# Software-pipeline timing of the edge-weight PSUM tiles (seeding and matmul steps) in the ordered GNN path

A Trainium2 kernel in Tile, reviewed for correctness before it was run.

## The reference

~~~python
import numpy as np
import jax
import jax.numpy as jnp
def _softmax(x, axis=-1):
    return jax.nn.softmax(x, axis=axis)
def _gelu(x):
    return jax.nn.gelu(x, approximate=True)
def _silu(x):
    return jax.nn.silu(x)
def _sigmoid(x):
    return jax.nn.sigmoid(x)
def _layernorm(x, axis=-1, eps=1e-05):
    m = jnp.mean(x, axis=axis, keepdims=True)
    v = jnp.var(x, axis=axis, keepdims=True)
    return (x - m) / jnp.sqrt(v + eps)
def _scatter_add(tgt, idx, src, axis=0):
    return tgt.at[idx].add(src)
def _segment_sum(src, seg, n):
    return jax.ops.segment_sum(src, seg, n)
kernel_name = 'mk_gnn_resnorm_d1_gnn_r16_c835c6'
def setup_inputs(seed: int=0):
    np.random.seed(seed)
    _w = jnp.asarray
    def _rec_inputs():
        import jax
        import jax.numpy as jnp
        _gk = jax.random.key(seed)
        x = -0.0006008 + 1.001 * jax.random.normal(jax.random.fold_in(_gk, 1), (6250, 256), jnp.float32)
        src = jax.random.randint(jax.random.fold_in(_gk, 2), (100000,), 0, 6250, jnp.int32)
        dst = jnp.minimum((6250 * jax.random.uniform(jax.random.fold_in(_gk, 3), (100000,)) ** 2.0).astype(jnp.int32), 99999)
        _o = jnp.argsort(dst, stable=True)
        src = src[_o]
        dst = dst[_o]
        edge_attr_32 = 0.000398968 + 1.00027 * jax.random.normal(jax.random.fold_in(_gk, 11), (100000, 32), jnp.float32)
        edge_type_3 = jax.random.randint(jax.random.fold_in(_gk, 13), (100000,), 0, 3, jnp.int32)
        return (x, src, dst, edge_attr_32, edge_type_3)
    x, src, dst, edge_attr_32, edge_type_3 = _rec_inputs()
    def _L0_gnn_setup():
        import jax, jax.numpy as jnp
        import numpy as np
        N_NODES = 625
        N_EDGES = 10000
        D = 256
        NUM_REL = 3
        NUM_DISTS = 32
        N_LAYERS = 3
        def _gcn_forward(x, edge_index, edge_type, edge_attr, weights, roots, biases, edge_w, edge_b):
            n = x.shape[0]
            src, dst = (edge_index[0], edge_index[1])
            ew = edge_attr @ edge_w + edge_b
            rel_masks = [(edge_type == i).astype(x.dtype) for i in range(NUM_REL)]
            inv_cnt = [1.0 / jnp.maximum(jax.ops.segment_sum(m, dst, num_segments=n), 1.0) for m in rel_masks]
            for l in range(N_LAYERS):
                residual = x
                msg = jax.nn.relu(x[src] * ew)
                out = jnp.zeros((n, D), dtype=x.dtype)
                for i in range(NUM_REL):
                    h = jax.ops.segment_sum(msg * rel_masks[i][:, None], dst, num_segments=n)
                    h = h * inv_cnt[i][:, None]
                    out = out + h @ weights[l, i]
                out = out + x @ roots[l] + biases[l]
                x = residual + jax.nn.relu(out)
            return x
        key = jax.random.key(seed)
        ks = jax.random.split(key, 12)
        s = 1.0 / np.sqrt(D)
        inp = {'x': jax.random.normal(ks[0], (N_NODES, D), dtype=jnp.float32), 'edge_index': jax.random.randint(ks[1], (2, N_EDGES), 0, N_NODES, dtype=jnp.int32), 'edge_type': jax.random.randint(ks[2], (N_EDGES,), 0, NUM_REL, dtype=jnp.int32), 'edge_attr': jax.random.normal(ks[3], (N_EDGES, NUM_DISTS), dtype=jnp.float32), 'weights': jax.random.normal(ks[4], (N_LAYERS, NUM_REL, D, D), dtype=jnp.float32) * s, 'roots': jax.random.normal(ks[5], (N_LAYERS, D, D), dtype=jnp.float32) * s, 'biases': jax.random.normal(ks[6], (N_LAYERS, D), dtype=jnp.float32) * 0.01, 'edge_w': jax.random.normal(ks[7], (NUM_DISTS, D), dtype=jnp.float32) * (1.0 / np.sqrt(NUM_DISTS)), 'edge_b': jax.random.normal(ks[8], (D,), dtype=jnp.float32) * 0.01}
        return inp
    _L0_gnn_all = _L0_gnn_setup()
    _L0_gnn_in = {k: v for k, v in _L0_gnn_all.items() if k in ('weights', 'roots', 'biases', 'edge_w', 'edge_b')}
    del _L0_gnn_all
    return {'x': x, 'src': src, 'dst': dst, 'edge_attr_32': edge_attr_32, 'edge_type_3': edge_type_3, 'L0_gnn_weights': _L0_gnn_in['weights'], 'L0_gnn_roots': _L0_gnn_in['roots'], 'L0_gnn_biases': _L0_gnn_in['biases'], 'L0_gnn_edge_w': _L0_gnn_in['edge_w'], 'L0_gnn_edge_b': _L0_gnn_in['edge_b']}
def reference(x, src, dst, edge_attr_32, edge_type_3, L0_gnn_weights, L0_gnn_roots, L0_gnn_biases, L0_gnn_edge_w, L0_gnn_edge_b):
    import jax
    import jax.numpy as jnp
    def _L0_gnn_ref(x, edge_index, edge_type, edge_attr, weights, roots, biases, edge_w, edge_b):
        import jax, jax.numpy as jnp
        import numpy as np
        N_NODES = 625
        N_EDGES = 10000
        D = 256
        NUM_REL = 3
        NUM_DISTS = 32
        N_LAYERS = 3
        def _gcn_forward(x, edge_index, edge_type, edge_attr, weights, roots, biases, edge_w, edge_b):
            n = x.shape[0]
            src, dst = (edge_index[0], edge_index[1])
            ew = edge_attr @ edge_w + edge_b
            rel_masks = [(edge_type == i).astype(x.dtype) for i in range(NUM_REL)]
            inv_cnt = [1.0 / jnp.maximum(jax.ops.segment_sum(m, dst, num_segments=n), 1.0) for m in rel_masks]
            for l in range(N_LAYERS):
                residual = x
                msg = jax.nn.relu(x[src] * ew)
                out = jnp.zeros((n, D), dtype=x.dtype)
                for i in range(NUM_REL):
                    h = jax.ops.segment_sum(msg * rel_masks[i][:, None], dst, num_segments=n)
                    h = h * inv_cnt[i][:, None]
                    out = out + h @ weights[l, i]
                out = out + x @ roots[l] + biases[l]
                x = residual + jax.nn.relu(out)
            return x
        return _gcn_forward(x, edge_index, edge_type, edge_attr, weights, roots, biases, edge_w, edge_b)
    edge_index = jnp.stack([src, dst])
    x = _layernorm(x + _L0_gnn_ref(x, edge_index, edge_type_3, edge_attr_32, L0_gnn_weights, L0_gnn_roots, L0_gnn_biases, L0_gnn_edge_w, L0_gnn_edge_b), axis=-1)
    return x
_drawn_inputs = setup_inputs
def setup_inputs(seed=0):
    import zlib
    import numpy as np
    out = dict(_drawn_inputs(seed))
    spreads = {}
    factors = {'L0_gnn_biases': 8.0, 'L0_gnn_edge_b': 8.0}
    for name, (base, spread) in spreads.items():
        noise = np.random.default_rng([zlib.crc32(name.encode()), seed]).standard_normal(out[name].shape)
        drawn = base * np.exp(spread * noise) if base else spread * noise
        out[name] = jnp.asarray(drawn.astype(out[name].dtype))
    for name, factor in factors.items():
        out[name] = (out[name] * factor).astype(out[name].dtype)
    return out
~~~

## The kernel before

This version passed the check below.

Parts that the change does not touch are left out, as marked.

~~~python
from contextlib import ExitStack
import concourse.bass as bass
import concourse.tile as tile
from concourse import mybir
from concourse.masks import make_identity
from concourse._compat import with_exitstack
F32 = mybir.dt.float32
BF = mybir.dt.bfloat16
I32 = mybir.dt.int32
AF = mybir.ActivationFunctionType
ALU = mybir.AluOpType
AX = mybir.AxisListType
PSUM = bass.MemoryType.PSUM
DRAM = bass.MemoryType.DRAM
EPS = 1e-5
def split_edges(n_edges):
    for p in range(128, 0, -1):
        if n_edges % p == 0:
            return p, n_edges // p
@with_exitstack
def general_path(
    ctx: ExitStack,
# ... lines 23 to 34 left out
):
    nc = tc.nc
    P = 128
    N, D = x.shape
    E, A = edge_attr.shape
    L, R = weights.shape[:2]
    NT = (N + P - 1) // P
    NP = NT * P
    K = R * NP
    HI = K // P
    NLAST = N - (NT - 1) * P
    EP, ET = split_edges(E)
    S = P - 1
    T = 4 * ((E // S + 1 + 3) // 4)
    ROWS = T * S + 1
    A1 = A + 1
    W = A + 3
    PAD = float(K + 1)
    DC = D // P
    NB = (R + 1) * DC
    const = ctx.enter_context(tc.tile_pool(name="const", bufs=1))
    dram = ctx.enter_context(tc.tile_pool(name="dram", bufs=1, space=DRAM))
    table = dram.tile([ROWS, W], F32, name="table")
    attr_t = dram.tile([A1, T * P], F32, name="attr_t")
    sums = dram.tile([K, D], F32, name="sums")
    x_mid = [dram.tile([N, D], F32, name=f"x_mid{l}") for l in range(L - 1)]
# ... lines 61 to 63 left out
    def after_all(ins, earlier):
        for e in earlier:
            tc.add_manual_dep(ins.ins, e.ins.name, mybir.DependencyInfo(
                mybir.DependencyClass.Sync, mybir.DependencyReason.DATA))
    ident = const.tile([P, P], F32, name="ident")
    make_identity(nc, ident)
    ident_b = const.tile([P, P], BF, name="ident_b")
    nc.vector.tensor_copy(ident_b, ident)
    iota_f = const.tile([P, P], F32, name="iota_f")
    nc.gpsimd.iota(iota_f, pattern=[[1, P]], base=0, channel_multiplier=0,
                   allow_small_or_imprecise_dtypes=True)
    rel = const.tile([P, P], F32, name="rel")
    nc.gpsimd.iota(rel, pattern=[[1, P]], base=0, channel_multiplier=-1,
                   allow_small_or_imprecise_dtypes=True)
    row_f = const.tile([P, 1], F32, name="row_f")
    nc.gpsimd.iota(row_f, pattern=[[1, 1]], base=0, channel_multiplier=1,
                   allow_small_or_imprecise_dtypes=True)
    before = const.tile([P, P], F32, name="before")
    nc.vector.tensor_scalar(before, rel, 0.0, None, op0=ALU.is_gt)
    after = const.tile([P, P], F32, name="after")
    nc.vector.tensor_scalar(after, rel, 0.0, None, op0=ALU.is_lt)
    shift = const.tile([P, P], F32, name="shift")
    nc.vector.tensor_scalar(shift, rel, 1.0, None, op0=ALU.is_equal)
    ones = const.tile([P, P], F32, name="ones")
    nc.vector.memset(ones, 1.0)
    b_sb = const.tile([1, L, D], F32, name="b_sb")
    nc.scalar.dma_start(b_sb, biases[None, :, :])
    ew_sb = const.tile([A1, D], F32, name="ew_sb")
    nc.scalar.dma_start(ew_sb[:A, :], edge_w)
    nc.scalar.dma_start(ew_sb[A:A1, :], edge_b[None, :])
    x0 = const.tile([P, NT, D], F32, name="x0")
# ... lines 95 to 99 left out
    inv = const.tile([P, HI], F32, name="inv")
    src_i = const.tile([P, T], I32, name="src_i")
    seg = const.tile([P, T], F32, name="seg")
    row_i = const.tile([P, T], I32, name="row_i")
    GA = 8
    with tc.tile_pool(name="keys", bufs=1) as keys, tc.tile_pool(name="hot", bufs=3) as hot, \
            tc.tile_pool(name="hist", bufs=1, space=PSUM) as hist_p:
        zero = keys.tile([P, 2048], F32, name="zero")
# ... lines 108 to 114 left out
        pad = keys.tile([P, W], F32, name="pad")
# ... lines 116 to 121 left out
        dst_i = keys.tile([EP, ET], I32, name="dst_i")
        nc.sync.dma_start(dst_i, dst.rearrange("(p t) -> p t", p=EP))
        typ_i = keys.tile([EP, ET], I32, name="typ_i")
        nc.sync.dma_start(typ_i, edge_type.rearrange("(p t) -> p t", p=EP))
        src_e = keys.tile([EP, ET], I32, name="src_e")
        nc.sync.dma_start(src_e, src.rearrange("(p t) -> p t", p=EP))
        lo_i = keys.tile([EP, ET], I32, name="lo_i")
        nc.vector.tensor_scalar(lo_i, dst_i, P - 1, None, op0=ALU.bitwise_and)
        hi_i = keys.tile([EP, ET], I32, name="hi_i")
        nc.vector.tensor_scalar(hi_i, dst_i, 7, None, op0=ALU.arith_shift_right)
        lo = keys.tile([EP, ET], BF, name="lo")
        nc.vector.tensor_copy(lo, lo_i)
        hi = keys.tile([EP, ET], BF, name="hi")
        nc.vector.scalar_tensor_tensor(hi, typ_i, float(NT), hi_i, op0=ALU.mult, op1=ALU.add)
        meta = keys.tile([EP, ET, 3], F32, name="meta")
        nc.vector.memset(meta[:, :, 0], 1.0)
        key = keys.tile([EP, ET], F32, name="key")
# ... lines 139 to 141 left out
        iota_b = keys.tile([P, HI if HI > P else P], BF, name="iota_b")
        nc.gpsimd.iota(iota_b, pattern=[[1, iota_b.shape[1]]], base=0, channel_multiplier=0,
                       allow_small_or_imprecise_dtypes=True)
        before_b = keys.tile([P, P], BF, name="before_b")
        nc.vector.tensor_copy(before_b, before)
        def one_hots(t0, g):
            oh_lo = hot.tile([EP, GA, P], BF, name="oh_lo")
            nc.vector.tensor_tensor(oh_lo[:, :g], iota_b[:EP, None, :P].to_broadcast([EP, g, P]),
                                    lo[:, t0:t0 + g, None].to_broadcast([EP, g, P]), op=ALU.is_equal)
            oh_hi = hot.tile([EP, GA, HI], BF, name="oh_hi")
# ... lines 152 to 154 left out
        count_p = hist_p.tile([P, HI], F32, name="count_p")
# ... lines 156 to 161 left out
        count = keys.tile([P, HI], F32, name="count")
        nc.vector.tensor_copy(count, count_p)
        least1 = keys.tile([P, HI], F32, name="least1")
        nc.vector.tensor_scalar(least1, count, 1.0, None, op0=ALU.max)
        nc.vector.reciprocal(inv, least1)
        run_a = keys.tile([P, HI], F32, name="run_a")
        run_b = keys.tile([P, HI], F32, name="run_b")
# ... lines 169 to 175 left out
        first_p = hist_p.tile([P, HI], F32, name="first_p")
        nc.tensor.matmul(first_p, before, count, start=True, stop=False)
        nc.tensor.matmul(first_p, ones, cur, start=False, stop=True)
        first = keys.tile([P, HI], F32, name="first")
        nc.vector.tensor_copy(first, first_p)
        used_p = hist_p.tile([P, HI], F32, name="used_p")
        nc.tensor.matmul(used_p, ident, first, start=True, stop=False, skip_group_check=True)
        place = keys.tile([EP, ET], F32, name="place")
        puts = []
        place_i = keys.tile([EP, ET], I32, name="place_i")
        with tc.tile_pool(name="rank", bufs=3) as rank, \
                tc.tile_pool(name="rank_p", bufs=2, space=PSUM) as rank_p:
            for t0 in range(0, ET, GA):
                g = min(GA, ET - t0)
                rec = rank.tile([EP, GA, W], F32, name="rec", bufs=4)
# ... lines 191 to 194 left out
                for h0 in range(0, g, 4):
                    h = min(4, g - h0)
                    row_p = rank_p.tile([P, 4, P], F32, name="row_p")
# ... lines 198 to 201 left out
                    lo_t = rank.tile([P, 4, P], F32, name="lo_t")
                    nc.vector.tensor_scalar(lo_t[:, :h, :EP], row_p[:, :h, :EP], row_f, None,
                                            op0=ALU.is_equal)
                    same = rank.tile([EP, 4, P], BF, name="same")
# ... lines 206 to 210 left out
                    for i0 in range(0, h, 2):
                        n = min(2, h - i0)
                        at_p = rank_p.tile([EP, 2, HI], F32, name="at_p")
                        for i in range(i0, i0 + n):
                            used = rank.tile([P, HI], F32, name="used", bufs=4)
                            nc.scalar.activation(used, used_p, AF.Copy)
                            j = h0 + i
                            nc.tensor.matmul(used_p, oh_lo[:, j, :], oh_hi[:, j, :], start=False,
                                             stop=(t0 + j == ET - 1), skip_group_check=True)
                            nc.tensor.matmul(at_p[:, i - i0, :], lo_t[:, i, :EP], used,
                                             start=True, stop=False)
                            nc.tensor.matmul(at_p[:, i - i0, :], same[:, i, :EP], oh_hi[:, j, :],
                                             start=False, stop=True)
                        mine = rank.tile([EP, 2, HI], F32, name="mine")
# ... lines 225 to 235 left out
    with tc.tile_pool(name="prep1", bufs=1) as prep1, tc.tile_pool(name="prep", bufs=3) as prep, \
            tc.tile_pool(name="prep_p", bufs=2, space=PSUM) as prep_p:
        key1 = prep1.tile([P, T], F32, name="key1")
        for t0 in range(0, T, GA):
            g = min(GA, T - t0)
            rec = prep.tile([P, GA, W], F32, name="rec_s")
# ... lines 242 to 246 left out
            turned = prep.tile([A1, GA, P], F32, name="turned")
            for h0 in range(0, g, 4):
                h = min(4, g - h0)
                turn_p = prep_p.tile([A1, 4, P], F32, name="turn_p")
# ... lines 251 to 255 left out
        begins = prep1.tile([P, T, 2], F32, name="begins")
        for c0 in range(0, T, 512):
            c1 = min(T, c0 + 512)
            prev_p = prep_p.tile([P, 512], F32, name="prev_p")
# ... lines 260 to 262 left out
            seg_p = prep_p.tile([P, 512], F32, name="prev_p")
# ... lines 264 to 266 left out
        nowhere = prep1.tile([P, 1], F32, name="nowhere")
        nc.vector.tensor_scalar(nowhere, row_f, PAD, None, op0=ALU.add)
        minus = prep1.tile([P, 1], F32, name="minus")
        nc.vector.tensor_scalar(minus, nowhere, 1.0, -1.0, op0=ALU.add, op1=ALU.mult)
        done = prep1.tile([P, 1], F32, name="done")
        nc.vector.tensor_scalar(done, row_f, 0.0, None, op0=ALU.is_gt)
        for c0 in range(0, T, 200):
            c1 = min(T, c0 + 200)
            to_p = prep_p.tile([P, 200, 2], F32, name="to_p")
            for t0 in range(c0, c1, 4):
                h = min(4, c1 - t0)
                oh = prep.tile([P, 4, P], F32, name="oh_seg")
# ... lines 279 to 283 left out
            to = prep.tile([P, 200, 2], F32, name="to")
            nc.vector.tensor_copy(to[:, :c1 - c0], to_p[:, :c1 - c0])
            row_s = prep.tile([P, 200], F32, name="row_s")
# ... lines 287 to 290 left out
    state = ctx.enter_context(tc.tile_pool(name="state", bufs=1))
    x_sb = state.tile([P, NT, D], F32, name="x_sb")
    edge = ctx.enter_context(tc.tile_pool(name="edge", bufs=3))
    wpool = ctx.enter_context(tc.tile_pool(name="wpool", bufs=1))
    node = ctx.enter_context(tc.tile_pool(name="node", bufs=1))
    eps = const.tile([P, 1], F32, name="eps")
    nc.vector.memset(eps, EPS)
    def edge_phase(l, x_rows, readers):
        with tc.tile_pool(name=f"edge_p{l}", bufs=3, space=PSUM) as edge_p:
            last, puts = None, []
            for t0 in range(0, T, 2):
                if t0 % GA == 0:
                    g = min(GA, T - t0)
                    at = edge.tile([A1, GA, P], F32, name="at", bufs=2)
                    nc.sync.dma_start(at[:, :g, :].rearrange("a g p -> a (g p)"),
                                      attr_t[:, t0 * P:(t0 + g) * P])
                xs = edge.tile([P, 2, D], F32, name="xs", bufs=2)
                ew_p = edge_p.tile([P, 2, D], F32, name="ew_p")
# ... lines 309 to 314 left out
                oh = edge.tile([P, 2, P], F32, name="oh")
                nc.vector.tensor_tensor(oh, iota_f[:, None, :].to_broadcast([P, 2, P]),
                                        seg[:, t0:t0 + 2, None].to_broadcast([P, 2, P]), op=ALU.is_equal)
                prod = edge.tile([P, 2, D], F32, name="prod", bufs=2)
                nc.vector.tensor_mul(prod, ew_p, xs)
                msg = edge.tile([P, 2, D], F32, name="msg", bufs=2)
                nc.scalar.activation(msg, prod, AF.Relu)
                sum_p = edge_p.tile([P, 2, D], F32, name="sum_p")
                for i in range(2):
                    if last is None:
                        nc.vector.memset(msg[0:1, 0, :], 0.0)
                    else:
# ... lines 327 to 329 left out
                res = edge.tile([P, 2, D], F32, name="res", bufs=2)
# ... lines 331 to 340 left out
    def load_weights(l):
        w_sb = wpool.tile([P, NB, D], F32, name="w_sb")
# ... lines 343 to 345 left out
    def node_phase(l, w_sb, x_in, x_out, puts):
        loads = []
        rows = sums.rearrange("(r c p) d -> c p r d", r=R, p=P)
        with tc.tile_pool(name=f"node_p{l}", bufs=2, space=PSUM) as node_p:
            for c in range(NT):
                n = P if c < NT - 1 else NLAST
                h = node.tile([P, R, D], F32, name="h", bufs=2)
                loads.append(nc.sync.dma_start(h, rows[c]))
                after_all(loads[-1], puts)
                hs = node.tile([P, R, D], F32, name="hs")
                nc.vector.tensor_mul(hs, h, inv[:, c::NT, None].to_broadcast([P, R, D]))
                t_p = node_p.tile([P, NB, P], F32, name="t_p")
# ... lines 358 to 361 left out
                t_s = node.tile([P, NB, P], F32, name="t_s")
                nc.scalar.activation(t_s[:, :NB // 2], t_p[:, :NB // 2], AF.Copy)
                nc.vector.tensor_copy(t_s[:, NB // 2:], t_p[:, NB // 2:])
                o_p = node_p.tile([P, D], F32, name="o_p")
# ... lines 366 to 368 left out
                nc.vector.scalar_tensor_tensor(x_sb[:, c, :], o_p, 0.0, x_in[:, c, :],
                                               op0=ALU.max, op1=ALU.add)
                if x_out is not None:
                    nc.scalar.dma_start(x_out[c * P:c * P + n, :], x_sb[:n, c, :])
                    continue
                y = node.tile([P, D], F32, name="y")
                nc.vector.tensor_add(y, x_sb[:, c, :], x0[:, c, :])
                stats = node.tile([P, nc.vector.BN_STATS_DIM], F32, name="stats")
                nc.vector.bn_stats(stats, y)
                mv = node.tile([P, nc.vector.BN_AGGR_DIM], F32, name="mv")
                nc.vector.bn_aggr(mv, stats)
                std = node.tile([P, 1], F32, name="std")
                nc.scalar.activation(std, mv[:, 1:2], AF.Sqrt, bias=eps)
                rstd = node.tile([P, 1], F32, name="rstd")
                nc.vector.reciprocal(rstd, std)
                o_s = node.tile([P, D], F32, name="o_s", bufs=2)
# ... lines 385 to 393 left out
def ordered_path(ctx, tc, x, attr_laid, A, weights, roots, biases, edge_w, edge_b, out, src, src_i, seg, place_i, consts, x_root,
                 first_rows, node_i):
    nc = tc.nc
    P = 128
    N, D = x.shape
    E = src.shape[0]
    L, R = weights.shape[:2]
    NT = (N + P - 1) // P
    T = (E + P - 1) // P
    T -= T % -2
    U = T // 2
    assert OCT * A == P
    DC = D // P
    WK = R * WIN
    AHEAD = 9
    order, _, _, least, most = schedule(N, E, 1)
    span_of = {u: s for s in spans_of(N, E) for u in range(*s)}
    reach = []
    for u, (lo, hi) in enumerate(zip(least, most)):
        if u < order[0]:
            reach.append((ASIDE + lo, ASIDE + hi))
        elif lo // RING == hi // RING:
# ... lines 416 to 419 left out
    dram = ctx.enter_context(tc.tile_pool(name="dram_o", bufs=1, space=DRAM))
    x_mid = [dram.tile([N, D], F32, name=f"x_mid{l}") for l in range(L - 1)]
    big = ctx.enter_context(tc.tile_pool(name="big", bufs=1))
    ew_sb = big.tile([P, 2, D], F32, name="ew_sb")
    nc.vector.memset(ew_sb, 0.0)
    for j in range(OCT):
        nc.scalar.dma_start(ew_sb[j * A:(j + 1) * A, j % 2, :], edge_w)
    seed = big.tile([P, 2, D], F32, name="seed")
    for i in range(2):
        nc.scalar.dma_start(seed[:, i, :], edge_b[None, :].to_broadcast([P, D]))
    bias = big.tile([PARTS, 2, D], BF, name="bias")
    with tc.tile_pool(name="bias_s", bufs=1) as bias_s:
        left = bias_s.tile([P, D], F32, name="left")
        nc.scalar.dma_start(left, edge_b[None, :].to_broadcast([P, D]))
        row = bias_s.tile([P, 1], F32, name="row")
        nc.vector.tensor_copy(row, node_i)
        is_row = bias_s.tile([P, PARTS], F32, name="is_row")
        part = bias_s.tile([P, D], BF, name="part")
        rows_of = bias_s.tile([P, D], F32, name="rows_of")
# ... lines 439 to 446 left out
    x_all = big.tile([P, NT, D], F32, name="x_all")
    acc = big.tile([P, DC + 1, R, ASIDE + 2 * P + WIN], F32, name="acc")
    inv = big.tile([P, NT, R], F32, name="inv")
    zero = big.tile([P, 1], F32, name="zero_o")
    nc.vector.memset(zero, 0.0)
    eps = big.tile([P, 1], F32, name="eps")
    nc.vector.memset(eps, EPS)
    full_ones = big.tile([P, P], BF, name="full_ones")
# ... lines 455 to 464 left out
    came = big.tile([P, 2 * FIRST, P], F32, name="came")
    came_i = came.bitcast(I32)
    edge = ctx.enter_context(tc.tile_pool(name="edge", bufs=2))
    rows = ctx.enter_context(tc.tile_pool(name="rows", bufs=ROWS))
    wpool = ctx.enter_context(tc.tile_pool(name="wpool", bufs=1))
    o_pool = ctx.enter_context(tc.tile_pool(name="o_p", bufs=1, space=PSUM))
    r_pool = ctx.enter_context(tc.tile_pool(name="r_p", bufs=1, space=PSUM))
    at_groups = list(dict.fromkeys(u // GROUP for u in order))
    def first_of(p, n):
        return p == 0 or order[p - 1] // n != order[p] // n
    def last_of(p, n):
        return p == U - 1 or order[p + 1] // n != order[p] // n
    def opens(u):
        p = order.index(u)
        return p == 0 or span_of[order[p - 1]] != span_of[u]
    def closes(u):
        p = order.index(u)
        return p == U - 1 or span_of[order[p + 1]] != span_of[u]
    def load_x(c0):
        n = min(6, NT - 1 - c0)
# ... lines 485 to 489 left out
    def load_root(l):
        r_sb = wpool.tile([P, DC, D], F32, name="r_sb")
        nc.sync.dma_start(r_sb, roots[l].rearrange("(c p) e -> p c e", p=P))
        b_sb = wpool.tile([P, D], F32, name="b_sb")
        nc.sync.dma_start(b_sb, biases[l:l + 1, :].to_broadcast([P, D]))
        return r_sb, b_sb
    def load_at(g):
        at = edge.tile([P, GROUP // 2, P], F32, name="at", bufs=3)
        nc.sync.dma_start(at.rearrange("p q e -> p (q e)"), attr_laid[g])
        return at
    def find_came():
        e = 2 * P * order[0]
        nc.scalar.dma_start(came_i.rearrange("p t e -> p (t e)"),
                            src[e:e + 2 * FIRST * P][None, :].to_broadcast([P, 2 * FIRST * P]))
        for t in range(2 * FIRST):
            nc.vector.tensor_scalar(came[:, t, :], came_i[:, t, :], node_i[:, 0:1], None, op0=ALU.is_equal)
    def layer(l, r_sb, b_sb, ats, early, pools):
        h_pool = pools.enter_context(tc.tile_pool(name="h_p", bufs=2, space=PSUM))
        ew_pool = pools.enter_context(tc.tile_pool(name="ew_p", bufs=OCT, space=PSUM))
# ... lines 509 to 514 left out
        w_sb = wpool.tile([P, R * DC, D], F32, name="w_sb")
        CH = DC + 1 if l == 0 else DC
# ... lines 517 to 520 left out
        def gather(u):
            p = order.index(u)
            if p < FIRST:
                xs[u // 2] = early[u // 2]
            else:
                if first_of(p, 2):
                    xs[u // 2] = room(rows, D)
                gather_pair(nc, xs[u // 2], x_rows, src_i, u)
        def pairs_of(q):
            return range(min(2, U - 2 * q))
        def seed_ew(q):
            for u in range(2 * q, 2 * q + len(pairs_of(q))):
                ew_ps[u] = ew_pool.tile([P, 2, D], F32, name="ew_p")
                if len(ew_ps) > OCT:
                    nc.scalar.activation(ew_ps[u], seed, AF.Copy)
        def make_ew(q):
            n = len(pairs_of(q))
            at = ats[2 * q // GROUP][:, q % (GROUP // 2), :]
            done = seen[0]
            seen[0] += n
            for k in range(max(0, min(n, OCT - done))):
                nc.tensor.matmul(ew_ps[2 * q + k].rearrange("p i d -> p (i d)"), full_ones[:PARTS, :],
                                 bias.rearrange("p i d -> p (i d)"), start=True, stop=False)
            for k in range(n):
                half = slice(k * 2 * A, (k + 1) * 2 * A)
                nc.tensor.matmul(ew_ps[2 * q + k].rearrange("p i d -> p (i d)"), at[half, :],
                                 ew_sb[half].rearrange("p i d -> p (i d)"), start=False, stop=True,
                                 skip_group_check=done + k >= OCT)
        def gather_early(p):
            u = order[p]
            if first_of(p, 2):
                early_next[u // 2] = room(rows, D)
            gather_pair(nc, early_next[u // 2], x_mid[l], src_i, u)
        def complete(q):
            for k in pairs_of(q):
                rest = (r_pool if k else o_pool).tile([P, 2, D], F32, name="r_p" if k else "o_p")
                for i in range(2):
                    nc.tensor.matmul(rest[:, i, :], came[:, 4 * q + 2 * k + i - 2 * order[0], :], x_all[:, 0, :],
                                     start=True, stop=True)
                nc.vector.tensor_add(xs[q][:, k], rest, xs[q][:, k])
        def weigh(q, pairs=None):
            pairs = pairs_of(q) if pairs is None else pairs
            for k in pairs:
                nc.vector.tensor_mul(xs[q][:, k], ew_ps[2 * q + k], xs[q][:, k])
            there = xs[q][:, pairs.start:pairs.stop]
            nc.scalar.activation(there, there, AF.Relu)
        def one_hot(q):
            ohs[q] = edge.tile([P, 4, WK], F32, name="oh", bufs=3)
            n = 2 * len(pairs_of(q))
            for t in range(n):
                nc.vector.tensor_scalar(ohs[q][:, t, :], iota_w, seg[:, 4 * q + t:4 * q + t + 1], None,
                                        op0=ALU.is_equal)
            if l == 0:
                oh_bs[q] = edge.tile([P, 4, WK], BF, name="oh_b", bufs=3)
                nc.scalar.activation(oh_bs[q][:, :n], ohs[q][:, :n], AF.Copy)
        def reduce(u):
# ... lines 577 to 579 left out
            if first:
                h_bank[bank] = h_pool.tile([P, 4 * P], F32, name="h_p")
# ... lines 582 to 599 left out
        def take(span):
            n = D + 1 if l == 0 else D
            h_ss[span] = edge.tile([P, D + 1], F32, name="h_s", bufs=4)
# ... lines 603 to 609 left out
        def add(span):
            u = span[0]
            if places[:1] != [u // 8]:
                u0 = u // 8 * 8
                _, loaded = nc.values_load_multi_w_load_instructions(
                    place_i[0:1, u0:min(u0 + 8, U)], engines=[mybir.EngineType.DVE], min_val=0,
                    max_val=ASIDE + 2 * P - 1, skip_runtime_bounds_check_because="it is a place in acc")
                places[:] = [u // 8, *loaded]
            place = nc.s_assert_within(places[1 + u % 8], *reach[u],
                                       skip_runtime_bounds_check_because="it is a place in acc")
            there = acc[:, :CH, :, bass.ds(place, WIN)]
            nc.vector.tensor_tensor(there, h_ps[span][:, :CH * WK].rearrange("p (c r w) -> p c r w", c=CH, r=R), there, op=ALU.add)
        def root_turn(c):
            rs[c] = r_pool.tile([P, 2, DC * P], F32, name="r_p")
            for d in range(DC):
                nc.tensor.transpose(rs[c][:, 0, d * P:(d + 1) * P], x_all[:, c, d * P:(d + 1) * P], ident)
        def root_turned(c):
            t_ss[c] = edge.tile([P, DC, P], F32, name="t_s", bufs=1)
# ... lines 628 to 635 left out
        def node_mul(c, part):
            n = min(P, N - c * P)
            slot = slot_of(c)
            o_p = o_ps[c, part] = (r_pool if part and c < 2 else o_pool).tile(
                [P, 2, D], F32, name="r_p" if part and c < 2 else "o_p")
            for j, r in enumerate(((0,), (1, 2))[part]):
                for d in range(DC):
                    nc.tensor.matmul(o_p[:n, j, :], acc[:, d, r, slot:slot + n], w_sb[:, r * DC + d, :],
# ... lines 644 to 660 left out
        def node_end(c, part):
            n = min(P, N - c * P)
            o_p = o_ps[c, part]
            if l == 0 and part == 0:
                nc.vector.tensor_scalar(inv[:n, c, :], o_p[:n, 1, :R], 1.0, None, op0=ALU.max)
                nc.vector.reciprocal(inv[:n, c, :], inv[:n, c, :])
            root = x_root[:n, at_root[c], :]
            for j, r in enumerate(((0,), (1, 2))[part]):
                nc.vector.scalar_tensor_tensor(root, o_p[:n, j, :], inv[:n, c, r:r + 1], root, op0=ALU.mult, op1=ALU.add)
            if part == 0:
                return
            nc.vector.scalar_tensor_tensor(x_all[:n, c, :], root, 0.0, x_all[:n, c, :], op0=ALU.max, op1=ALU.add)
            if l < L - 1:
                nc.sync.dma_start(x_mid[l][c * P:c * P + n, :], x_all[:n, c, :])
                return
            stats = edge.tile([P, nc.vector.BN_STATS_DIM], F32, name="stats")
            nc.vector.bn_stats(stats[:n], x_all[:n, c, :])
            mv = mvs[c] = edge.tile([P, nc.vector.BN_AGGR_DIM + 1], F32, name="mv")
            nc.vector.bn_aggr(mv[:n, :nc.vector.BN_AGGR_DIM], stats[:n])
        def deviate(c):
            n = min(P, N - c * P)
            nc.scalar.activation(mvs[c][:n, 2:3], mvs[c][:n, 1:2], AF.Sqrt, bias=eps[:n])
        def norm(c):
            n = min(P, N - c * P)
            mv = mvs[c]
            nc.vector.reciprocal(mv[:n, 1:2], mv[:n, 2:3])
            nc.vector.tensor_scalar(x_all[:n, c, :], x_all[:n, c, :], mv[:n, 0:1], mv[:n, 1:2],
                                    op0=ALU.subtract, op1=ALU.mult)
            nc.sync.dma_start(out[c * P:c * P + n, :], x_all[:n, c, :])
        def load_x0(c):
            n = min(P, N - c * P)
            x0s[c] = edge.tile([P, D], F32, name="x0", bufs=2)
            if n < P:
                nc.vector.memset(x0s[c], 0.0)
            nc.sync.dma_start(x0s[c][:n, :], x[c * P:c * P + n, :])
        node_at = {s: c for c, s in enumerate(starts)}
        turns_of = [node_at[s] for s in sorted(node_at)]
        at_root = {c: (j + 2 * FIRST) % ROOTS for j, c in enumerate(turns_of)}
        root_at = {}
        for j, c in enumerate(turns_of):
            step = max(3 + int((U - 110) * (1 - (1 - j / NT) ** 0.5)), max(root_at, default=-1) + 6)
            if j >= ROOTS:
                step = max(step, starts[turns_of[j - ROOTS]] + 5)
            assert step + 8 <= starts[c]
            root_at[step] = c
        for it in range(-11, max(starts) + 8):
            def pair(k):
                return order[it + k] if 0 <= it + k < U else None
            if pair(AHEAD) is not None:
                gather(pair(AHEAD))
            if l < L - 1 and 0 <= it + AHEAD - U < FIRST:
                gather_early(it + AHEAD - U)
            if l == 0 and it == 20:
                find_came()
            if pair(AHEAD) is not None and pair(AHEAD) // GROUP not in ats:
                ats[pair(AHEAD) // GROUP] = load_at(pair(AHEAD) // GROUP)
            if l == 0 and it >= -4 and (it + 4) % 20 == 0 and (it + 4) // 20 * 6 < NT - 1:
                load_x((it + 4) // 20 * 6)
            if it == 10:
                nc.sync.dma_start(w_sb, weights[l].rearrange("r (c p) e -> p (r c) e", p=P))
            if l == L - 1 and it + 2 in root_at:
                load_x0(root_at[it + 2])
            if l < L - 1 and it == U - 10:
                r_next = load_root(l + 1)
            if l < L - 1 and U - 10 <= it < U - 8:
                ats_next[at_groups[it - U + 10]] = load_at(at_groups[it - U + 10])
            if pair(0) is not None:
                reduce(pair(0))
            for span in take_at.get(it, ()):
                take(span)
            if pair(5) is not None and first_of(it + 5, 2):
                make_ew(pair(5) // 2)
            for span in turn_at.get(it, ()):
                turn(span)
            if pair(3) is not None and first_of(it + 3, 2):
                if l > 0 and it + 3 < FIRST:
                    complete(pair(3) // 2)
                if pair(3) // 2 != order[-1] // 2:
                    weigh(pair(3) // 2)
            if pair(3) is not None and pair(3) // 2 == order[-1] // 2:
                weigh(pair(3) // 2, range(pair(3) % 2, pair(3) % 2 + 1))
            if pair(6) is not None and first_of(it + 6, 2):
                seed_ew(pair(6) // 2)
            if it - 6 in root_at:
                root_keep(root_at[it - 6])
            if it in root_at:
                root_turn(root_at[it])
            if it - 2 in root_at:
                root_turned(root_at[it - 2])
            if it - 3 in root_at:
                root_mul(root_at[it - 3])
            if it == moved:
                move()
            if it - 2 == moved:
                clear(P)
            if it - 2 in node_at:
                node_end(node_at[it - 2], 0)
            if it - 4 in node_at:
                node_end(node_at[it - 4], 1)
                clear(slot_of(node_at[it - 4]))
            if it + 1 in node_at and slot_of(node_at[it + 1]) == 0:
                wrap()
            if it in node_at:
                node_mul(node_at[it], 0)
            if it - 2 in node_at:
                node_mul(node_at[it - 2], 1)
            if it - 5 in node_at and l == L - 1:
                deviate(node_at[it - 5])
            if it - 6 in node_at and l == L - 1:
                norm(node_at[it - 6])
            if pair(2) is not None and first_of(it + 2, 2):
                one_hot(pair(2) // 2)
            for span in add_at.get(it, ()):
                add(span)
        return (*r_next, ats_next, early_next)
    with tc.manual_schedule():
        state = (*load_root(0), {}, first_rows)
        for l in range(L):
            with ExitStack() as pools:
                state = layer(l, *state, pools)
WIN = 40
RING = 1024
ASIDE = RING + WIN
ROOTS = 24
GROUP = 8
ROWS = 8
OCT = 4
PARTS = 3
FIRST = 6
ASTRAY = 1024
def spans_of(N, E):
    P = 128
    U = -(-E // (2 * P))
    K = first_pairs(N, E)
# ... lines 795 to 808 left out
def first_pairs(N, E):
    P = 128
    U = -(-E // (2 * P))
    done = min(U, -(-int(E * min(1.0, (P / N) ** 0.5)) // (2 * P)) + 4)
    return -(-done // GROUP) * GROUP
def order_of(N, E):
    U = -(-E // 256)
    K = first_pairs(N, E)
    return list(range(K, U)) + list(range(K - 1, -1, -1))
def stages(N, E, share):
    order = order_of(N, E)
    at = {u: p for p, u in enumerate(order)}
    spans = sorted(spans_of(N, E), key=lambda s: min(at[s[0]], at[s[1] - 1]))
    opens = [min(at[u], at[v - 1]) for u, v in spans]
    closes = [max(at[u], at[v - 1]) for u, v in spans]
    taken, turns, added, banks = {}, {}, {}, {}
    groups, n = [], 0
    while n < len(spans):
        m = n + 1
        while m < min(n + share, len(spans)) and closes[m] - closes[m - 1] <= 4:
            m += 1
        groups.append(range(n, m))
        n = m
    for k, group in enumerate(groups):
        done = closes[group[-1]]
        late = k + 2 < len(groups)
        some = any(turned(spans[n]) for n in group)
        by = min(opens[groups[k + 2][0]] - 1, done + (4 if some else 3)) if late else 0
        by = max(by, done + 1 + some)
        for j, n in enumerate(group):
            s = spans[n]
            banks[s] = k, j
            added[s] = by
            if turned(s):
                turns[s] = max(done + 1, by - 1)
                taken[s] = max(done + 1, turns[s] - 1)
            elif late and j < len(group) - 1:
                added[s] = max(done + 1, by - 1)
    return taken, turns, added, banks
def schedule(N, E, share):
    P = 128
    U = -(-E // (2 * P))
    NT = -(-N // P)
    K = first_pairs(N, E)
    spans = spans_of(N, E)
    order = order_of(N, E)
    added = {s: p + 1 for s, p in stages(N, E, share)[2].items()}
    done = []
    for c in range(NT):
        edges = E * min(1.0, (P * (c + 1) / N) ** 0.5)
        u = U if c == NT - 1 else min(U, -(-int(edges) // (2 * P)) + 4)
        done.append(max(added[s] for s in spans if s[0] >= K and (s[0] < u or s[0] == K)))
    node = lambda e: int(N * min(1.0, max(0.0, e / E)) ** 2)
    least = [node(2 * P * u - ASTRAY) for u in range(U)]
    most = [node(2 * P * u + ASTRAY) for u in range(U)]
# ... lines 864 to 866 left out
    for c in range(2, NT):
        step = starts[c] = max(done[c] + 2, step + 4)
    starts[1] = max([step + 4] + [added[s] for s in spans if s[0] < K and any(most[u] + WIN > P for u in range(*s))])
    starts[0] = max(max(added.values()), starts[1] + 4)
    for u, v in spans:
        p = added[u, v]
# ... lines 873 to 878 left out
        else:
            assert most[u] <= 2 * P and (p <= starts[1] or most[u] + WIN <= P)
    return order, starts, moved, least, most
def room(rows, D):
    return rows.tile([128, 2, 2, D], F32, name="xs", bufs=ROWS)
# ... lines 884 to 889 left out
def kernel_body(ctx, tc, x, src, dst, edge_attr, edge_type, weights, roots, biases, edge_w,
                            edge_b, attr_laid, src_laid, dst_laid, type_laid, out):
    nc = tc.nc
    P = 128
    N, D = x.shape
    E = src.shape[0]
    NT = (N + P - 1) // P
    TC = src_laid.shape[1]
    T = (E + P - 1) // P
    T -= T % -2
    U = T // 2
    WK = 3 * WIN
    K = schedule(N, E, 1)[0][0]
    keep = ctx.enter_context(tc.tile_pool(name="keep", bufs=1))
    ident = keep.tile([P, P], F32, name="ident_o")
    make_identity(nc, ident)
    ones = keep.tile([1, P], F32, name="ones_o")
    nc.vector.memset(ones, 1.0)
    iota_w = keep.tile([P, WK], F32, name="iota_w")
    nc.gpsimd.iota(iota_w, pattern=[[1, WK]], base=0, channel_multiplier=0,
                   allow_small_or_imprecise_dtypes=True)
    node_i = keep.tile([P, 1], F32, name="node_i")
    nc.gpsimd.iota(node_i, pattern=[[0, 1]], base=0, channel_multiplier=1, allow_small_or_imprecise_dtypes=True)
    src_i = keep.tile([P, TC], I32, name="src_io")
    seg = keep.tile([P, TC], F32, name="seg_o")
    place_i = keep.tile([1, U], I32, name="place_i")
    flag = keep.tile([1, 1], I32, name="flag")
    x_root = keep.tile([P, ROOTS, D], F32, name="x_root")
    with tc.tile_pool(name="look", bufs=1) as look, tc.tile_pool(name="look_p", bufs=2, space=PSUM) as look_p, \
            tc.manual_schedule():
        nc.sync.dma_start(src_i, src_laid)
        dst_raw = look.tile([P, TC], I32, name="dst_raw")
        nc.scalar.dma_start(dst_raw, dst_laid)
        typ_raw = look.tile([P, TC], I32, name="typ_raw")
        nc.sync.dma_start(typ_raw, type_laid)
        limits = look.tile([1, 2, U], F32, name="limits")
        nc.gpsimd.iota(limits, pattern=[[2 * ASTRAY, 2], [2 * P, U]], base=-ASTRAY, channel_multiplier=0,
                       allow_small_or_imprecise_dtypes=True)
        ends = look.tile([P, 4], F32, name="ends")
        nc.vector.memset(ends, 0.0)
        base_i = look.tile([1, U + 1], I32, name="base_i")
        nc.vector.memset(base_i, 0)
        nc.vector.tensor_scalar(limits, limits, 0.0, float(E), op0=ALU.max, op1=ALU.min)
        nc.vector.scalar_tensor_tensor(limits, limits, N / E ** 2, limits, op0=ALU.mult, op1=ALU.mult)
        first_rows = {}
        for u in schedule(N, E, 1)[0][:FIRST]:
            if u // 2 not in first_rows:
                j = 4 * len(first_rows)
                first_rows[u // 2] = x_root[:, j:j + 4, :].rearrange("p (k i) d -> p k i d", k=2)
            gather_pair(nc, first_rows[u // 2], x, src_i, u)
        dst_t = look.tile([P, TC], F32, name="dst_t")
        nc.vector.tensor_copy(dst_t, dst_raw)
        base = look.tile([1, U], F32, name="base")
        nc.vector.tensor_scalar(base, dst_t[0:1, 0:2 * U:2], float(N - 1), 0.0, op0=ALU.min, op1=ALU.max)
        base_g = look.tile([1, U], F32, name="base_g")
        nc.vector.tensor_copy(base_g, base)
# ... lines 946 to 948 left out
        base_p = look_p.tile([P, 512], F32, name="base_p", bufs=1)
# ... lines 950 to 952 left out
        astray = look.tile([1, 1], F32, name="astray")
        nc.vector.tensor_reduce(astray, limits, AX.XY, ALU.max)
        off = look.tile([P, TC], F32, name="off")
        nc.vector.tensor_tensor(off[:, :2 * U].rearrange("p (u i) -> p u i", i=2),
                                dst_t[:, :2 * U].rearrange("p (u i) -> p u i", i=2),
                                base_p[:, :U, None].to_broadcast([P, U, 2]), op=ALU.subtract)
        tiles, last = divmod(E, P)
        nc.vector.tensor_reduce(ends[:, 0:1], off[:, :tiles], AX.X, ALU.max)
        nc.vector.tensor_reduce(ends[:, 2:3], off[:, :tiles], AX.X, ALU.min)
        if last:
# ... lines 963 to 965 left out
        beyond = look.tile([P, 1], F32, name="beyond")
        nc.vector.tensor_tensor(beyond, ends[:, 0:1], ends[:, 1:2], op=ALU.max)
        nc.vector.tensor_scalar(beyond, beyond, float(1 - WIN), None, op0=ALU.add)
        nc.vector.scalar_tensor_tensor(beyond, ends[:, 2:3], -1.0, beyond, op0=ALU.mult, op1=ALU.max)
        beyond_p = look_p.tile([1, P], F32, name="beyond_p", bufs=1)
        nc.tensor.transpose(beyond_p, beyond, ident)
        worst = look.tile([1, 1], F32, name="worst")
        nc.vector.tensor_reduce(worst, beyond_p, AX.X, ALU.max)
        nc.vector.tensor_tensor(worst, worst, astray, op=ALU.max)
        nc.vector.tensor_scalar(flag, worst, 0.0, None, op0=ALU.is_gt)
        typ_t = look.tile([P, TC], F32, name="typ_t")
        nc.vector.tensor_copy(typ_t, typ_raw)
        nc.vector.tensor_copy(base_i[:, :U], base_g)
        ring_i = look.tile([1, U + 1], I32, name="ring_i")
        nc.vector.tensor_scalar(ring_i, base_i, RING - 1, None, op0=ALU.bitwise_and)
        ring = look.tile([1, U + 1], F32, name="ring")
# ... lines 982 to 992 left out
_INS = ['x', 'src', 'dst', 'edge_attr_32', 'edge_type_3', 'L0_gnn_weights', 'L0_gnn_roots',
        'L0_gnn_biases', 'L0_gnn_edge_w', 'L0_gnn_edge_b']
def laid_out(inputs):
    import numpy as _np
    P = 128
    attr = _np.asarray(inputs["edge_attr_32"])
    E, A = attr.shape
    U = -(-E // (2 * P))
    G = -(-U // GROUP)
    rows = _np.zeros((G * GROUP * 2 * P, A), attr.dtype)
    rows[:E] = attr
    laid = rows.reshape(G, GROUP // 2, 2, 2, P, A).transpose(0, 2, 3, 5, 1, 4)
    out = {"attr_laid": _np.ascontiguousarray(laid).reshape(G, OCT * A, GROUP // 2 * P)}
    for name, pad in (("src", 0), ("dst", 0), ("edge_type_3", 1000)):
        a = _np.full(U * 2 * P, pad, _np.asarray(inputs[name]).dtype)
# ... lines 1008 to 1010 left out
def kernel(**inputs):
# ... lines 1012 to 1018 left out
    for name in _INS:
        a = _np.ascontiguousarray(inputs[name])
        arrays[f"in_{name}_dram"] = a
        args.append(nc.dram_tensor(f"in_{name}_dram", a.shape, _mybir.dt.from_np(a.dtype),
                                   kind="ExternalInput").ap())
    for name, a in laid_out(inputs).items():
        arrays[f"in_{name}_dram"] = a
        args.append(nc.dram_tensor(f"in_{name}_dram", a.shape, _mybir.dt.from_np(a.dtype),
                                   kind="ExternalInput").ap())
    shape = tuple(inputs["x"].shape)
    args.append(nc.dram_tensor("out_0_dram", shape, _mybir.dt.float32, kind="ExternalOutput").ap())
# ... lines 1030 to 1034 left out
~~~

## The change

The change prepares each edge-weight tile as early as its PSUM bank allows, so the tensor engine's edge-weight matmuls finish further ahead of the multiply that reads them. A table `seed_at` is computed once per layer. For each pair of edge blocks it takes the later of seven steps ahead and the step at which the previous occupants of its two banks are multiplied. The seed copy runs at that step and the matmuls run one step later, so the bias seed and the PSUM accumulation work as before.

~~~diff
--- before.py
+++ after.py
@@ -702,8 +702,13 @@
             if j >= ROOTS:
                 step = max(step, starts[turns_of[j - ROOTS]] + 5)
             assert step + 8 <= starts[c]
             root_at[step] = c
+        at_first = {u // 2: p for p, u in reversed(list(enumerate(order)))}
+        seed_at = {}
+        for q, p in at_first.items():
+            used = [order[j - OCT] // 2 for j in range(p, p + len(pairs_of(q))) if j >= OCT]
+            seed_at[max([p - 7] + [at_first[x] - 3 for x in used])] = q
         for it in range(-11, max(starts) + 8):
             def pair(k):
                 return order[it + k] if 0 <= it + k < U else None
             if pair(AHEAD) is not None:
@@ -727,10 +732,10 @@
             if pair(0) is not None:
                 reduce(pair(0))
             for span in take_at.get(it, ()):
                 take(span)
-            if pair(5) is not None and first_of(it + 5, 2):
-                make_ew(pair(5) // 2)
+            if it - 1 in seed_at:
+                make_ew(seed_at[it - 1])
             for span in turn_at.get(it, ()):
                 turn(span)
             if pair(3) is not None and first_of(it + 3, 2):
                 if l > 0 and it + 3 < FIRST:
@@ -738,10 +743,10 @@
                 if pair(3) // 2 != order[-1] // 2:
                     weigh(pair(3) // 2)
             if pair(3) is not None and pair(3) // 2 == order[-1] // 2:
                 weigh(pair(3) // 2, range(pair(3) % 2, pair(3) % 2 + 1))
-            if pair(6) is not None and first_of(it + 6, 2):
-                seed_ew(pair(6) // 2)
+            if it in seed_at:
+                seed_ew(seed_at[it])
             if it - 6 in root_at:
                 root_keep(root_at[it - 6])
             if it in root_at:
                 root_turn(root_at[it])
~~~

## The check

The check is the build for the chip, then a run in the instruction-level simulator with its race detector on. The run must end, and the outputs must be finite and agree with the reference within bounds. The ways it can end:

A. it passes
B. a data race: two accesses to the same memory (SBUF, PSUM or DRAM) that nothing orders, a PSUM bank conflict among them
C. a semaphore race: a wait that different increments can meet, or an increment or clear that is not ordered with a wait and can change what the wait sees
D. deadlock or hang: instructions wait on each other for ever, whether the build finds the cycle, the simulator stops, or the run times out
E. NaN or inf turns up in an output or on the way
F. wrong values: finite, but they differ from the reference by more than the check allows
G. a read of memory that was never written or still holds another tile's data, or an access out of bounds
H. the build refuses the kernel: no space, an operand or instruction that the hardware rules do not allow, or a check of the builder such as low-precision accumulation
I. the chip stops the program with an error

## The review, before the run

**Sizes.** With E=100000 and N=6250, U is 391. `first_pairs` gives ceil(14310/256)+4 = 60, rounded up to K=64. `order` is 64..390 at positions 0..326, then 63..0 at positions 327..390. U is odd, so q=195 holds only u=390.

**Reuse of the `ew_p` banks (the main risk).** `ew_pool` has `bufs=OCT`, four banks of 2 KiB. Tile number j therefore takes the bank of tile j-4, whose last reader is `nc.vector.tensor_mul(xs[q][:, k], ew_ps[2 * q + k], xs[q][:, k])` in `weigh`. That runs at step `at_first - 3`.
- In the regular stretch, the pair at position p replaces the pair at p-4, which is weighed at step p-7. The seed is also at p-7.
- Inside one trip the `weigh` block stands above `if it in seed_at: seed_ew(...)`, so the reader is emitted before the overwrite. Tile orders the ACT write after the DVE read, and the slot wait points backwards in program order.

**The seam, where parity changes.**
- q=195 (p=326) uses tile 322, q=193: seed 319.
- q=31 (p=327) uses tiles 323 and 324, q=193 and 194: max(320, 319, 321) = 321. `weigh(194)` runs at 321, before the seed.
- q=30 (p=329) uses tiles 325 and 326, q=194 and 195: max(322, 321, 323) = 323. `weigh(195)` runs at 323.
- q=29 (p=331) uses tiles 327 and 328, both q=31: 324. `weigh(31)` runs at 324.
- After that the seed returns to p-7, ending with q=0 at 382.

A fixed p-7 would have seeded q=31 and q=30 before their banks were read. The `max` prevents that.

**Keys of `seed_at`.** A collision would drop a pair and leave `ew_ps` without its entry. The keys are the odd numbers -7..317 for q=32..194, then 319, 321, 323, 324, 326, ..., 382. That is 196 distinct keys for 196 pairs. They rise with position, so allocation order still equals position order.

**Seed before matmul before read.** `make_ew` runs at seed+1. The tightest cases are q=31 (seed 321, matmul 322, weigh 324) and q=30 (323, 324, 326). Elsewhere the steps are p-7, p-6 and p-3. The first key is -7 and the loop starts at -11. The last matmul is at 383, well before `max(starts) + 8`.

**Written-bits.** The first four tiles, q=32 and q=33, skip the ACT seed because `len(ew_ps) > OCT` is false. They get the `start=True` bias matmul through `seen`. q=34 is seeded at -3 with `len(ew_ps)` at 5, after `weigh(32)` at -3. `seen` advances in the same order as allocation, so each bank is opened exactly once per layer. Later `start=False` matmuls add onto the ACT data because the bits stay set: the Trainium skill's PSUM page says ACT writes neither set nor clear them.

**`at` operands.** A group starting at position p is loaded at p-9 and first used at p-6. Group 7 is loaded at 318 and used at 322. The three `at` buffers hold: the load of group m at 8m-9 replaces group m-3, last used at 8m-24. The two preloads for the next layer, at steps 381 and 382, replace groups last used at 367 and 375.

**Last pair.** The split `weigh` of q=0 at 386 and 387 has no later seed after it.

**Python scope.** The new layer locals are `q`, `p`, `used`, `at_first` and `seed_at`. The `x` inside the list comprehension has its own scope, so the tensor `x` read by `load_x0` is intact. `seed` is not rebound.

**Deadlock.** Under `tc.manual_schedule()` every new dependency and slot wait points to an earlier instruction in program order, so no cycle forms.

**Numerics, shapes, space.** Operands, accumulation order and pool sizes are unchanged. PSUM stays at 1+1+2+4 = 8 banks.

The least trusted place is the seam at steps 319 to 325, where seed and read share a trip. The statement order settles it.

Chances: A 94%, B 1%, C 0.5%, D 2%, E 0.3%, F 1%, G 0.7%, H 0.4%, I 0.1%.

Forecast: A

## The result

The version passed the check. It also gave the right result on a Trainium2 chip.

## An earlier try

An earlier version of this change deadlocked:

~~~text
DeadlockException: Deadlock detected!
Tile ew_p_9472 (needed by I-9473, InstActivation from kernel.py::535) is waiting for a slot of tag 'ew_p' (without tag= or offset=, a tile's tag is its name) of pool 'ew_p' (bufs=4); all of that tag's slots are held by ew_p_9384, ew_p_9402, ew_p_9404, ew_p_9470.
Tile xs_9624 (needed by I-9627, InstDMACopy from kernel.py::886) is waiting for a slot of tag 'xs' (without tag= or offset=, a tile's tag is its name) of pool 'rows' (bufs=8); all of that tag's slots are held by xs_9183, xs_9256, xs_9309, xs_9331, xs_9387, xs_9456, xs_9511, xs_9569.
Tile h_p_9493 (needed by I-9494, InstMatmult from kernel.py::596) is waiting for a slot of tag 'h_p' (without tag= or offset=, a tile's tag is its name) of pool 'h_p' (bufs=2); all of that tag's slots are held by h_p_9428, h_p_9463.
If the tiles on a line above must be live at the same time, raise bufs= for their tag or give some of them another tag.
  line 1030, in kernel: with _tile.TileContext(nc) as tc:
~~~

From that version to this one:

~~~diff
--- before.py
+++ after.py
@@ -697,18 +697,23 @@
         turns_of = [node_at[s] for s in sorted(node_at)]
         at_root = {c: (j + 2 * FIRST) % ROOTS for j, c in enumerate(turns_of)}
         root_at = {}
         for j, c in enumerate(turns_of):
             step = max(3 + int((U - 110) * (1 - (1 - j / NT) ** 0.5)), max(root_at, default=-1) + 6)
             if j >= ROOTS:
                 step = max(step, starts[turns_of[j - ROOTS]] + 5)
             assert step + 8 <= starts[c]
             root_at[step] = c
+        at_first = {u // 2: p for p, u in reversed(list(enumerate(order)))}
+        seed_at = {}
+        for q, p in at_first.items():
+            used = [order[j - OCT] // 2 for j in range(p, p + len(pairs_of(q))) if j >= OCT]
+            seed_at[max([p - 7] + [at_first[x] - 3 for x in used])] = q
         for it in range(-11, max(starts) + 8):
             def pair(k):
                 return order[it + k] if 0 <= it + k < U else None
             if pair(AHEAD) is not None:
                 gather(pair(AHEAD))
             if l < L - 1 and 0 <= it + AHEAD - U < FIRST:
                 gather_early(it + AHEAD - U)
             if l == 0 and it == 20:
                 find_came()
@@ -722,31 +727,31 @@
                 load_x0(root_at[it + 2])
             if l < L - 1 and it == U - 10:
                 r_next = load_root(l + 1)
             if l < L - 1 and U - 10 <= it < U - 8:
                 ats_next[at_groups[it - U + 10]] = load_at(at_groups[it - U + 10])
             if pair(0) is not None:
                 reduce(pair(0))
             for span in take_at.get(it, ()):
                 take(span)
-            if pair(6) is not None and first_of(it + 6, 2):
-                make_ew(pair(6) // 2)
+            if it - 1 in seed_at:
+                make_ew(seed_at[it - 1])
             for span in turn_at.get(it, ()):
                 turn(span)
             if pair(3) is not None and first_of(it + 3, 2):
                 if l > 0 and it + 3 < FIRST:
                     complete(pair(3) // 2)
                 if pair(3) // 2 != order[-1] // 2:
                     weigh(pair(3) // 2)
             if pair(3) is not None and pair(3) // 2 == order[-1] // 2:
                 weigh(pair(3) // 2, range(pair(3) % 2, pair(3) % 2 + 1))
-            if pair(7) is not None and first_of(it + 7, 2):
-                seed_ew(pair(7) // 2)
+            if it in seed_at:
+                seed_ew(seed_at[it])
             if it - 6 in root_at:
                 root_keep(root_at[it - 6])
             if it in root_at:
                 root_turn(root_at[it])
             if it - 2 in root_at:
                 root_turned(root_at[it - 2])
             if it - 3 in root_at:
                 root_mul(root_at[it - 3])
             if it == moved:
~~~

## Which parts matter

Each of these was run through the same check:

- the change without its part at lines 731 to 732 (from `if pair(5) is not None and first_of(it + 5, 2):`) of the kernel before: passed the check

## Why

Apart from two pairs at the seam, the change moves the seed of an `ew_p` tile to seven steps before its pair, one step earlier than before. `ew_pool` has `bufs=OCT`, four slots. Tile number j therefore needs the slot of tile j-4, whose last reader is the `tensor_mul` in `weigh`, three steps before that tile's pair.

**Regular stretch.** A pair at position p replaces tiles whose `weigh` runs at p-7, the trip of the new seed. In the loop body `weigh(...)` stands above `if it in seed_at: seed_ew(seed_at[it])`. The reader is therefore earlier in code, and Tile orders the seed after it.

**The seam.** U is 391, so q=195 holds only u=390, at position 326. From position 327 on, parity has shifted.
- q=31 (position 327) replaces tiles 323 and 324. Tile 324 belongs to q=194, weighed at 321, so a fixed p-7 = 320 is one trip early.
- q=30 (position 329) replaces tiles 325 and 326. Tile 326 is u=390, weighed at 323, so p-7 = 322 is one trip early.

`max([p - 7] + [at_first[x] - 3 for x in used])` gives 321 and 323 there, the steps the old code used. From q=29 on, the seed is at p-7 again.

**The earlier try decides this.** It used `pair(7)` for the seed, p-7 everywhere, and the build found a deadlock. Its message fits q=30:
- Two tiles of one `seed_ew` call are two numbers apart, as each tile is followed by one activation: tile 9472 goes with I-9473.
- So 9402 and 9404 are one pair, 9470 and 9472 the next, and 9384 stands alone before them.
- Tiles 326 (u=390), 327 and 328 (q=31), and 329 and 330 (q=30) have exactly that shape.

In code order the waiter is the second seed of q=30, in trip 322. The holder of its slot, the tile of u=390, is released by `weigh(195)`, in trip 323. The waiting activation stands before the multiply that would free its slot, so the scalar engine stops there. The message also shows a matmul waiting for `h_p` and a gather waiting for `xs`.

A forward wait was not always fatal. In the same try q=31 was also one trip early, yet 9402 and 9404 both hold slots. A later instruction on another engine can still release a slot if nothing behind the waiter is needed first. Which dependency kept `weigh(195)` from running is not settled: the bodies of `take`, `turn` and `reduce` are largely left out.

**Seed before matmul before read.** `if it - 1 in seed_at` puts `make_ew` one trip after its seed. The tightest cases are q=31 (321, 322, then `weigh` at 324) and q=30 (323, 324, then 326). The run without this part kept `make_ew` at `pair(5)`, p-5, and passed. Seeds are at the latest at p-6, so that also keeps the order. The earlier matmul is not needed for correctness.

**Keys.** `seed_at` is a dict keyed by step, so two pairs on one step would lose one. Here the keys are -7, -5, ..., 317, 319, 321, 323, 324, 326, ..., 382, all distinct. A collision was not run.

**First tiles.** q=32 and q=33 open the four banks with the `start=True` bias matmul. q=34 is the first with `len(ew_ps) > OCT` and is seeded at -3, after `weigh(32)` in the same trip. Tile order and the `seen` count both follow position, as before.

Not run: a fixed p-7 seed with `make_ew` at p-5, which would separate the two parts of the earlier try; the seed block placed above `weigh`; and sizes with another parity.

## On a chip

This version also gave the right result on a Trainium2 chip, so the seeded accumulation is confirmed there for this run. It depends on written-bits left set in PSUM, which the Trainium skill's page on PSUM says scalar-engine writes neither set nor clear. Whether the earlier seeds save time on the chip is not shown.

## The review in hindsight

The review was right, and the step that decided it was the count at the seam. It listed the two pairs whose banks are freed late and concluded: "A fixed p-7 would have seeded q=31 and q=30 before their banks were read. The `max` prevents that." The earlier try, which had the fixed p-7, deadlocked on `ew_p`, and the tile numbers in its message fit q=30.

It also checked the order inside one trip, with `weigh` above `seed_ew`. The new table relies on that to keep its slot waits pointing back, since in the regular stretch the seed and the read of the tile it replaces share a step; the other order was not run.

Its deadlock paragraph rests on one condition: every new dependency and slot wait points back in code order. The evidence agrees, and shows that the condition is stricter than needed, because q=31 in the earlier try waited forward and still got its slots.

## What to carry to other kernels

When a producer in a hand-ordered software pipeline is moved earlier, write down for each tile which earlier tile holds its slot and at which step that tile's last reader is emitted. Do this above all where the order changes direction or a group is short, since a fixed lead that fits the regular stretch can put the write before the read it waits for. Taking the later of the wished step and the reader's step, with the reader emitted first inside the trip, kept every `ew_p` slot wait pointing back here. If the schedule is a dict keyed by step, check also that no two entries share a key.
